# Pacing the row scatters and gathers on the gpsimd queue by the count of finished halves, with later starts for the combine chains

A Trainium2 kernel in raw Bass, reviewed for correctness before it was run.

## The reference

~~~python
import numpy as np
import jax
import jax.numpy as jnp
def _softmax(x, axis=-1):
    return jax.nn.softmax(x, axis=axis)
def _gelu(x):
    return jax.nn.gelu(x, approximate=True)
def _silu(x):
    return jax.nn.silu(x)
def _sigmoid(x):
    return jax.nn.sigmoid(x)
def _layernorm(x, axis=-1, eps=1e-05):
    m = jnp.mean(x, axis=axis, keepdims=True)
    v = jnp.var(x, axis=axis, keepdims=True)
    return (x - m) / jnp.sqrt(v + eps)
def _scatter_add(tgt, idx, src, axis=0):
    return tgt.at[idx].add(src)
def _segment_sum(src, seg, n):
    return jax.ops.segment_sum(src, seg, n)
kernel_name = 'mk_macaron_d1_jaxref_r8_cd50b3'
def setup_inputs(seed: int=0):
    np.random.seed(seed)
    _w = jnp.asarray
    def _L0_attn_setup():
        import jax, jax.numpy as jnp
        import numpy as np
        B, S, D = (4, 256, 128)
        def _wkv(k, v, time_decay, u):
            w = -jnp.exp(time_decay)
            b, s, d = k.shape
            aa = jnp.zeros((b, d), k.dtype)
            bb = jnp.zeros((b, d), k.dtype)
            pp = jnp.full((b, d), -1e+30, k.dtype)
            def step(carry, kv):
                aa, bb, pp = carry
                kk, vv = kv
                ww = u + kk
                p = jnp.maximum(pp, ww)
                e1 = jnp.exp(pp - p)
                e2 = jnp.exp(ww - p)
                out = (e1 * aa + e2 * vv) / (e1 * bb + e2)
                ww2 = w + pp
                p2 = jnp.maximum(ww2, kk)
                e1b = jnp.exp(ww2 - p2)
                e2b = jnp.exp(kk - p2)
                return ((e1b * aa + e2b * vv, e1b * bb + e2b, p2), out)
            _, outs = jax.lax.scan(step, (aa, bb, pp), (k.transpose(1, 0, 2), v.transpose(1, 0, 2)))
            return outs.transpose(1, 0, 2)
        key = jax.random.key(seed)
        ks = jax.random.split(key, 10)
        s = 0.02
        return {'x': jax.random.normal(ks[0], (B, S, D), jnp.float32), 'time_mix_k': jax.random.uniform(ks[1], (1, 1, D), jnp.float32), 'time_mix_v': jax.random.uniform(ks[2], (1, 1, D), jnp.float32), 'time_mix_r': jax.random.uniform(ks[3], (1, 1, D), jnp.float32), 'time_decay': jax.random.normal(ks[4], (D,), jnp.float32) * 0.1, 'time_first': jax.random.normal(ks[5], (D,), jnp.float32) * 0.1, 'Wk': jax.random.normal(ks[6], (D, D), jnp.float32) * s, 'Wv': jax.random.normal(ks[7], (D, D), jnp.float32) * s, 'Wr': jax.random.normal(ks[8], (D, D), jnp.float32) * s, 'Wo': jax.random.normal(ks[9], (D, D), jnp.float32) * s}
    _L0_attn_in = _L0_attn_setup()
    def _L0_ffn_setup():
        import jax, jax.numpy as jnp
        import numpy as np
        TOP_K = 2
        key = jax.random.key(seed)
        ks = jax.random.split(key, 5)
        B, T, D, F, E = (4, 256, 128, 512, 8)
        s = 0.02
        return {'x': jax.random.normal(ks[0], (B, T, D), jnp.float32), 'gate_w': jax.random.normal(ks[1], (D, E), jnp.float32) * s, 'w1': jax.random.normal(ks[2], (E, D, F), jnp.float32) * s, 'w3': jax.random.normal(ks[3], (E, D, F), jnp.float32) * s, 'w2': jax.random.normal(ks[4], (E, F, D), jnp.float32) * s}
    _L0_ffn_in = _L0_ffn_setup()
    _d = {'L0_attn_x': _L0_attn_in['x'], 'L0_attn_time_mix_k': _L0_attn_in['time_mix_k'], 'L0_attn_time_mix_v': _L0_attn_in['time_mix_v'], 'L0_attn_time_mix_r': _L0_attn_in['time_mix_r'], 'L0_attn_time_decay': _L0_attn_in['time_decay'], 'L0_attn_time_first': _L0_attn_in['time_first'], 'L0_attn_Wk': _L0_attn_in['Wk'], 'L0_attn_Wv': _L0_attn_in['Wv'], 'L0_attn_Wr': _L0_attn_in['Wr'], 'L0_attn_Wo': _L0_attn_in['Wo'], 'L0_ffn_gate_w': _L0_ffn_in['gate_w'], 'L0_ffn_w1': _L0_ffn_in['w1'], 'L0_ffn_w3': _L0_ffn_in['w3'], 'L0_ffn_w2': _L0_ffn_in['w2']}
    _x0 = _d['L0_attn_x']
    _d['L0_attn_x'] = jax.random.normal(jax.random.fold_in(jax.random.key(seed), 1), (8, 512, 128), dtype=_x0.dtype)
    del _x0
    return _d
def reference(L0_attn_x, L0_attn_time_mix_k, L0_attn_time_mix_v, L0_attn_time_mix_r, L0_attn_time_decay, L0_attn_time_first, L0_attn_Wk, L0_attn_Wv, L0_attn_Wr, L0_attn_Wo, L0_ffn_gate_w, L0_ffn_w1, L0_ffn_w3, L0_ffn_w2):
    def _L0_attn_ref(x, time_mix_k, time_mix_v, time_mix_r, time_decay, time_first, Wk, Wv, Wr, Wo):
        import jax, jax.numpy as jnp
        import numpy as np
        B, S, D = (4, 256, 128)
        def _wkv(k, v, time_decay, u):
            w = -jnp.exp(time_decay)
            b, s, d = k.shape
            aa = jnp.zeros((b, d), k.dtype)
            bb = jnp.zeros((b, d), k.dtype)
            pp = jnp.full((b, d), -1e+30, k.dtype)
            def step(carry, kv):
                aa, bb, pp = carry
                kk, vv = kv
                ww = u + kk
                p = jnp.maximum(pp, ww)
                e1 = jnp.exp(pp - p)
                e2 = jnp.exp(ww - p)
                out = (e1 * aa + e2 * vv) / (e1 * bb + e2)
                ww2 = w + pp
                p2 = jnp.maximum(ww2, kk)
                e1b = jnp.exp(ww2 - p2)
                e2b = jnp.exp(kk - p2)
                return ((e1b * aa + e2b * vv, e1b * bb + e2b, p2), out)
            _, outs = jax.lax.scan(step, (aa, bb, pp), (k.transpose(1, 0, 2), v.transpose(1, 0, 2)))
            return outs.transpose(1, 0, 2)
        shifted = jnp.concatenate([jnp.zeros_like(x[:, :1, :]), x[:, :-1, :]], axis=1)
        xk = x * time_mix_k + shifted * (1.0 - time_mix_k)
        xv = x * time_mix_v + shifted * (1.0 - time_mix_v)
        xr = x * time_mix_r + shifted * (1.0 - time_mix_r)
        k = jnp.einsum('bsd,ed->bse', xk, Wk)
        v = jnp.einsum('bsd,ed->bse', xv, Wv)
        r = jax.nn.sigmoid(jnp.einsum('bsd,ed->bse', xr, Wr))
        wkv = _wkv(k, v, time_decay, time_first)
        out = jnp.einsum('bsd,ed->bse', r * wkv, Wo)
        return out
    def _L0_ffn_ref(x, gate_w, w1, w3, w2):
        import jax, jax.numpy as jnp
        import numpy as np
        TOP_K = 2
        logits = jnp.einsum('btd,de->bte', x, gate_w)
        probs = jax.nn.softmax(logits, axis=-1)
        expert_weights, expert_indices = jax.lax.top_k(probs, TOP_K)
        expert_weights = expert_weights / expert_weights.sum(-1, keepdims=True)
        E = w1.shape[0]
        out = jnp.zeros_like(x)
        for i in range(E):
            wi = jnp.where(expert_indices == i, expert_weights, 0.0).sum(-1)
            h = jax.nn.silu(jnp.einsum('btd,df->btf', x, w1[i])) * jnp.einsum('btd,df->btf', x, w3[i])
            out = out + jnp.einsum('btf,fd->btd', h, w2[i]) * wi[..., None]
        return out
    x = L0_attn_x
    x = x + 0.5 * _L0_ffn_ref(_layernorm(x, axis=-1), L0_ffn_gate_w, L0_ffn_w1, L0_ffn_w3, L0_ffn_w2)
    x = x + _L0_attn_ref(_layernorm(x, axis=-1), L0_attn_time_mix_k, L0_attn_time_mix_v, L0_attn_time_mix_r, L0_attn_time_decay, L0_attn_time_first, L0_attn_Wk, L0_attn_Wv, L0_attn_Wr, L0_attn_Wo)
    x = x + 0.5 * _L0_ffn_ref(_layernorm(x, axis=-1), L0_ffn_gate_w, L0_ffn_w1, L0_ffn_w3, L0_ffn_w2)
    return x
_drawn_inputs = setup_inputs
def setup_inputs(seed=0):
    import zlib
    import numpy as np
    out = dict(_drawn_inputs(seed))
    spreads = {}
    factors = {'L0_attn_time_mix_k': 8.0,
     'L0_attn_time_mix_v': 8.0,
     'L0_attn_time_mix_r': 8.0,
     'L0_attn_time_decay': 8.0,
     'L0_attn_time_first': 8.0,
     'L0_attn_Wk': 8.0,
     'L0_attn_Wv': 4.048,
     'L0_attn_Wr': 8.0,
     'L0_attn_Wo': 4.162,
     'L0_ffn_gate_w': 7.76,
     'L0_ffn_w1': 6.832,
     'L0_ffn_w3': 6.801,
     'L0_ffn_w2': 6.792}
    for name, (base, spread) in spreads.items():
        noise = np.random.default_rng([zlib.crc32(name.encode()), seed]).standard_normal(out[name].shape)
        drawn = base * np.exp(spread * noise) if base else spread * noise
        out[name] = jnp.asarray(drawn.astype(out[name].dtype))
    for name, factor in factors.items():
        out[name] = (out[name] * factor).astype(out[name].dtype)
    return out
~~~

## The kernel before

This version passed the check below.

Parts that the change does not touch are left out, as marked.

~~~python
from collections import Counter, namedtuple
from contextlib import ExitStack
import concourse.bass as bass
from concourse import mybir
ALU = mybir.AluOpType
ACT = mybir.ActivationFunctionType
AX = mybir.AxisListType
F32 = mybir.dt.float32
F16 = mybir.dt.float16
BF16 = mybir.dt.bfloat16
I32 = mybir.dt.int32
U8 = mybir.dt.uint8
P = 128
B, S, D = 8, 512, 128
E, F, TOPK = 8, 512, 2
FC = F // P
JU = S // P
UNITS = (3, 3, 2)
GROUPS = len(UNITS)
U0 = tuple(sum(UNITS[:g]) for g in range(GROUPS))
UG = max(UNITS)
JG = UG * JU
T = 256
TH = T // P
NT = tuple((u * S * TOPK + E * (T - 1)) // T for u in UNITS)
RUNS = 2 * GROUPS
START = tuple(sum(NT[q % GROUPS] for q in range(r)) for r in range(RUNS + 1))
TILES = START[RUNS]
HALVES = 2 * TILES
EPS = 1e-5
WS = 64.0
MAGIC = 0x5F3759DF
NEG = -1e30
BIG = 3e38
WRING = 4
XSLOTS = 3
SLOTS = 2
RING = 2 * SLOTS
LOOPED = 168
NORM = [("stats", 0), ("rsqrt", 1), ("norm", 2), ("hi", 3), ("lo", 4), ("turn", 4), ("xnT", 5), ("logits", 6),
        ("keep", 7)]
MIX = [("combine", 0), ("mstats", 1), ("mrsqrt", 2), ("mnorm", 3), ("hi_m", 4), ("lo_m", 5), ("turn_m", 6),
       ("xT", 7), ("pk", 8), ("k", 9), ("pv", 9), ("v", 10), ("pr", 10), ("peak", 10), ("gaps", 11), ("r", 11),
       ("exps", 12), ("exps2", 12), ("sum_a", 14), ("sum_b", 15), ("weigh", 16), ("total", 17), ("divide", 18),
       ("divide2", 19), ("att", 20), ("out", 21), ("add", 22)]
CHOOSE = [("pick", 0), ("pick2", 1), ("count", 2), ("place", 3), ("place2", 4), ("scatter", 5), ("tiles", 5),
          ("weights", 6)]
MIX_DONE = [step for step, _ in MIX].index("att") + 1
HOLDS = [("turn", "A", "xnT"), ("turn_m", "A", "xT"), ("pv", "A", "v"), ("out", "A", "add"), ("count", "A", "place2"),
         ("logits", "B", "keep"), ("pk", "B", "k"), ("pr", "B", "r"), ("count", "B", "place"),
         ("norm", "xn", "lo"), ("mnorm", "xn", "lo_m"), ("xnT", "xnT", "keep"), ("pick", "routing", "weights"),
         ("peak", "gaps", "exps2"), ("exps", "exps", "total"), ("sum_a", "sums", "att")]
COST = {"dve": {"combine": 1.5, "stats": 1.2, "mstats": 1.2, "rsqrt": 1.5, "mrsqrt": 1.5, "norm": 1.3, "mnorm": 1.3,
                "lo": 0.6, "lo_m": 0.6, "peak": 1.2, "gaps": 1.4, "sum_a": 1.2, "sum_b": 1.2, "weigh": 1.2,
                "total": 1.2, "divide": 1.5, "divide2": 1.7, "att": 1.5, "add": 0.6, "pick": 1.3, "pick2": 1.3,
                "place": 2.2, "place2": 1.2, "tiles": 0.8, "weights": 0.9},
        "act": {"hi": 0.5, "hi_m": 0.5, "xnT": 0.5, "keep": 0.2, "xT": 1.0, "k": 0.5, "v": 0.5, "r": 0.5,
                "exps": 1.7, "exps2": 1.7, "count": 2.6}}
ROOM = {"dve": 2.9, "act": 4}
Chain = namedtuple("Chain", "steps run unit start follows done")
def make_plan():
    chains = []
    def chain(steps, run, b, first, follows=()):
        chains.append(Chain(steps, run, b, first, list(follows), []))
        return chains[-1]
    def route(run, normed):
        chain(CHOOSE, run, 0, 0, normed)
    for run in range(1, GROUPS):
        route(run, [chain(NORM, run, b, 0) for b in range(UNITS[run])])
    for g in range(GROUPS):
        stored = 2 * START[g + 1] + 2
        mixed = [chain(MIX, g, b, stored + 3 + 4 * b) for b in range(UNITS[g])]
        route(GROUPS + g, [chain(NORM, GROUPS + g, b, 0, [mixed[b]]) for b in range(UNITS[g])])
    for g in range(GROUPS - 1):
        stored = 2 * START[GROUPS + g + 1] + 2
        for b in range(UNITS[g]):
            chain([("combine", 0), ("write", 3)], GROUPS + g, b, stored + 3 + 4 * b)
    first = range(UNITS[0])
    plan = [(-1, "stats", 0, b) for b in first] + [(-1, "rsqrt", 0, 0)]
    plan += [(-1, "norm", 0, b) for b in first]
    plan += [(-1, step, 0, b) for b in first for step in ("turn", "xnT", "logits", "keep")]
    plan += [(-1, "hi", 0, b) for b in first] + [(-1, "pick", 0, 0), (-1, "pick2", 0, 0), (-1, "count", 0, 0)]
    plan += [(-1, "lo", 0, b) for b in first]
    plan += [(-1, step, 0, 0) for step, _ in CHOOSE[3:]]
    held = {}
    for half in range(HALVES):
        load, wanted = Counter(), set()
        for g in range(RUNS - 1):
            if half == 2 * START[g + 1] + 2:
                plan += [(half, "gather", g, b) for b in range(UNITS[g % GROUPS])]
        for k, (steps, run, b, start, follows, done) in enumerate(chains):
            lane = [c for c in chains[:k] if c.steps is steps]
            while len(done) < len(steps):
                step, at = steps[len(done)]
                due = done[-1] + at - steps[len(done) - 1][1] if done else start
                takes = [what for name, what, _ in HOLDS if name == step]
                frees = [what for _, what, name in HOLDS if name == step]
                if (half < due or any(len(c.done) <= len(done) for c in lane[-1:])
                        or any(len(c.done) < len(c.steps) or c.done[-1] >= half for c in follows)):
                    break
                if wanted & set(takes):
                    break
                if any(held.get(what) is not None for what in takes if what not in frees):
                    wanted.update(takes)
                    break
                if (step == "xT" and any(c.done and len(c.done) < MIX_DONE for c in lane[:-1])
                        or step == "keep" and any(len(c.done) < 2 or c.done[1] >= half for c in chains
                                                  if c.steps is CHOOSE and c.run < run)
                        or any(load[eng] and load[eng] + COST[eng].get(step, 0) > ROOM[eng] for eng in COST
                               if step in COST[eng])):
                    break
                for what in frees:
                    held[what] = None
                for what in takes:
                    held[what] = k
                for eng in COST:
                    load[eng] += COST[eng].get(step, 0)
                done.append(half)
                plan.append((half, step, run, b))
    assert all(len(c.done) == len(c.steps) for c in chains)
    last = [(HALVES, step, RUNS - 1, b) for step in ("gather", "combine", "write") for b in range(UNITS[-1])]
    return plan + last
PLAN = make_plan()
def count(steps, upto):
    order = [p[1:] for p in PLAN if p[1] in steps]
    return order.index(upto) + 1
def wait(eng, sem, value):
    if not isinstance(value, int) or value > 0:
        eng.wait_ge(sem, value)
def in_order(eng, half, step, halves, before_halves=None):
    for _, name, run, b in (p for p in PLAN if p[0] < 0):
        step(name, run, b)
    if before_halves:
        before_halves()
    for n in range(LOOPED):
        half(n, n % RING)
        for _, name, run, b in (p for p in PLAN if p[0] == n):
            step(name, run, b)
    at = LOOPED
    stops = sorted({-(-p[0] // RING) * RING for p in PLAN if LOOPED <= p[0] < HALVES} | {halves})
    for stop in stops:
        if stop > at:
            with eng.Fori(at // RING, stop // RING) as i:
                for k in range(RING):
                    half(i * RING + k, k)
            at = stop
        for _, name, run, b in (p for p in PLAN if LOOPED <= p[0] < HALVES and -(-p[0] // RING) * RING == stop):
            step(name, run, b)
def last_steps(step):
    for _, name, run, b in (p for p in PLAN if p[0] == HALVES):
        step(name, run, b)
def macaron_kernel(nc, x, channel_vecs, att_w, gate, w1, w3, w2, out):
    with ExitStack() as ctx:
        def sb(name, shape, dt=F32):
            return ctx.enter_context(nc.sbuf_tensor(name, shape, dt))
        def ps(name, shape, dt=F32):
            return ctx.enter_context(nc.psum_tensor(name, shape, dt))
        def sem(name):
            return ctx.enter_context(nc.semaphore(name))
        rows_in = [nc.dram_tensor(f"rows_in{g}", (NT[g] * T, 2 * D), F16, kind="Internal").ap() for g in range(GROUPS)]
        rows_out = [nc.dram_tensor(f"rows_out{g}", (NT[g] * T, D), F32, kind="Internal").ap() for g in range(GROUPS)]
        xres = sb("xres", [P, B * JU, D])
        up_w = sb("up_w", [P, E, 4, F], F16)
        down_w = sb("down_w", [P, E, FC, D])
        stage_w = sb("stage_w", [P, 2, WRING, F])
        gate_w = sb("gate_w", [P, E])
        att_raw = sb("att_raw", [P, 4, D])
        qkv_f = sb("qkv_f", [P, 6, D])
        qkv_w = sb("qkv_w", [P, 6, 2, D], F16)
        vecs = sb("vecs", [P, 5])
        omix = sb("omix", [P, 3])
        wdec = sb("wdec", [P, 2])
        wfull = sb("wfull", [P, S])
        ident = sb("ident", [P, P])
        ident16 = sb("ident16", [P, P], F16)
        upper = sb("upper", [P, P], BF16)
        ones16 = sb("ones16", [P, P], BF16)
        zrow = sb("zrow", [P, 2 * D], F16)
        e_desc = sb("e_desc", [P, JG, E])
        t_iota = sb("t_iota", [P, max(NT), E])
        stats = sb("stats", [P, JU, 6])
        mv = sb("mv", [P, B, JU, 2])
        var = sb("var", [P, B, JU])
        bits = sb("bits", [P, B, JU], I32)
        rstd = sb("rstd", [P, B, JU])
        nwt = sb("nwt", [P, B, JU])
        xn = sb("xn", [P, XSLOTS, JU, D])
        parts = sb("parts", [P, B * JU, 2 * D], F16)
        xnT = sb("xnT", [P, S])
        logit = sb("logit", [P, JG, E])
        rt = [sb(f"rt{i}", [P, JG, E]) for i in range(3)]
        pick = [sb(f"pick{i}", [P, JG, E]) for i in range(2)]
# ... lines 193 to 211 left out
        yrow = sb("yrow", [P, SLOTS, TH, D])
        yg = sb("yg", [P, UG, TOPK, JU, D])
        xT = sb("xT", [P, 2, 2, S + 2], F16)
        kk = sb("kk", [P, 2, S])
# ... lines 216 to 244 left out
        s_uplo = sem("up_lo_made")
        s_qf = sem("qkv_folded")
        s_qhi = sem("qkv_hi_made")
        s_qlo = sem("qkv_lo_made")
        s_wexp = sem("decay_exp_made")
        s_chain = sem("dve_chain")
        s_xn = sem("xn_made")
        s_hi = sem("parts_hi_made")
        s_lo = sem("parts_lo_made")
        s_afull = sem("bankA_full")
        s_aread = sem("bankA_read")
        s_bfull = sem("bankB_full")
        s_bread = sem("bankB_read")
        s_chosen = sem("chosen_made")
        s_ed = sem("gap_exp_made")
        s_slots = sem("slots_made")
        s_eid = sem("tile_experts_made")
        s_scat = [sem(f"scattered{g}") for g in range(GROUPS)]
        s_rin = [sem(f"tile_in{i}") for i in range(SLOTS)]
        s_turn = sem("tile_turned")
        s_rT = sem("tile_copied")
        s_up = sem("up_done")
        s_sil = sem("silu_done")
        s_h = sem("h_made")
        s_y = sem("down_done")
        s_yrow = sem("y_copied")
        s_yst = [sem(f"y_stored{i}") for i in range(SLOTS)]
        s_gat = [sem(f"gathered{b}") for b in range(UG)]
        s_comb = sem("combined")
        s_min = sem("minmax_made")
        s_exp = sem("exps_made")
        s_sums = sem("sums_made")
        s_att = sem("att_made")
        s_out = sem("out_stored")
        block = ctx.enter_context(nc.Block())
        A_STEPS = ("turn", "turn_m", "pv", "out", "count")
        B_STEPS = ("logits", "pk", "pr", "count")
        NORMS = ("norm", "mnorm")
        SPLITS = {"norm": "hi", "mnorm": "hi_m"}
        def units(run, b):
            u = U0[run % GROUPS] + b
            return u, slice(u * JU, (u + 1) * JU)
        def tile_of(n, k):
            return (n - k) // 2 + k // 2, k // 2
        def xn_slot(name, run, b):
            return (count(NORMS, (name, run, b)) - 1) % XSLOTS
        @block.sync
        def _(sp):
            xv = x.rearrange("b (j p) d -> p (b j) d", p=P)
            ov = out.rearrange("b (j p) d -> p (b j) d", p=P)
            for u in range(UNITS[0]):
                sp.dma_start(xres[:, u * JU:(u + 1) * JU, :], xv[:, u * JU:(u + 1) * JU, :]).then_inc(s_x[0], 16)
            sp.dma_start(gate_w[:], gate).then_inc(s_small, 16)
            sp.dma_start(vecs[:], channel_vecs).then_inc(s_small, 16)
            sp.dma_start(att_raw[:], att_w).then_inc(s_small, 16)
            def fill(g):
                sp.dma_start(rows_in[g].rearrange("(p r) c -> p r c", p=P),
                             zrow[:, None, :].to_broadcast([P, NT[g] * TH, 2 * D])).then_inc(s_fill[g], 16)
            sp.wait_ge(s_zrow, 1)
            fill(0)
            def stage(k, e):
                for n, a in enumerate((w1, w3)):
                    sp.dma_start(stage_w[:, n, k, :], a[bass.ds(e, 1), :, :].rearrange("e d f -> d (e f)")
                                 ).then_inc(s_stage[k], 16)
            for k in range(WRING):
                stage(k, k)
            sp.dma_start(down_w[:], w2.rearrange("e (c p) d -> p e c d", p=P)).then_inc(s_w2, 16)
            for g in range(1, GROUPS):
                js = slice(U0[g] * JU, (U0[g] + UNITS[g]) * JU)
                sp.dma_start(xres[:, js, :], xv[:, js, :]).then_inc(s_x[g], 16)
                fill(g)
            for e in range(WRING, E):
                sp.wait_ge(s_uplo, e - WRING + 1)
                stage(e % WRING, e)
            def rows(tensors, t):
                run = max(r for r in range(RUNS) if START[r] <= t)
                i = t - START[run]
                return tensors[run % GROUPS][i * T:(i + 1) * T, :].rearrange("(h p) c -> p h c", p=P)
            def load(t):
                if t in START:
                    run = START.index(t)
                    sp.wait_ge(s_scat[run % GROUPS], 16 * TOPK * JU * UNITS[run % GROUPS] * (run // GROUPS + 1))
                wait(sp, s_turn, t - SLOTS + 1)
                sp.dma_start(rin[:, t % SLOTS, :, :], rows(rows_in, t)).then_inc(s_rin[t % SLOTS], 16)
            def store(t):
                sp.wait_ge(s_yrow, t + 1)
                sp.dma_start(rows(rows_out, t), yrow[:, t % SLOTS, :, :]).then_inc(s_yst[t % SLOTS], 16)
            def step(name, run, b):
                if name == "write":
                    u, js = units(run, b)
                    sp.wait_ge(s_comb, count(("combine",), ("combine", run, b)))
                    sp.dma_start(ov[:, js, :], xres[:, js, :]).then_inc(s_out, 16)
            for t in range(SLOTS):
                load(t)
            for t in range(TILES + 1):
                if t + SLOTS < TILES:
                    load(t + SLOTS)
                if t >= 1:
                    store(t - 1)
                for _, name, run, b in (p for p in PLAN if p[0] in (2 * t, 2 * t + 1)):
                    step(name, run, b)
            sp.wait_ge(s_out, 16 * B)
        @block.gpsimd
        def _(pool):
            pool.memset(ident[:], 0.0).then_inc(s_const, 1)
            pool.memset(upper[:], 0.0).then_inc(s_const, 1)
            pool.wait_ge(s_const, 2)
            pool.affine_select(out=ident[:], in_=ident[:], compare_op=ALU.not_equal, fill=1.0, base=0,
                               pattern=[[-1, P]], channel_multiplier=1).then_inc(s_const, 1)
            pool.affine_select(out=upper[:], in_=upper[:], compare_op=ALU.is_ge, fill=1.0, base=0,
                               pattern=[[-1, P]], channel_multiplier=1).then_inc(s_const, 1)
            pool.wait_ge(s_const, 4)
            pool.tensor_copy(ident16[:], ident[:]).then_inc(s_const, 1)
            pool.iota(e_desc[:], [[0, JG], [-1, E]], E, 0, allow_small_or_imprecise_dtypes=True).then_inc(s_const, 1)
            pool.iota(t_iota[:], [[1, max(NT)], [0, E]], 0, 0, allow_small_or_imprecise_dtypes=True).then_inc(s_const, 1)
            for _, name, run, b in PLAN:
                g = run % GROUPS
                if name == "scatter":
                    pool.wait_ge(s_slots, run + 1)
                    pool.wait_ge(s_lo, max(count(("lo", "lo_m"), ("lo", run, i)) for i in range(UNITS[g])))
                    if run < GROUPS:
                        pool.wait_ge(s_fill[g], 16)
                    for j in range(U0[g] * JU, (U0[g] + UNITS[g]) * JU):
                        for c in range(TOPK):
                            pool.indirect_dma_start(
                                rows_in[g][:], bass.IndirectOffsetOnAxis(ap=slot[:, c, j:j + 1], axis=0),
                                parts[:, j, :], None).then_inc(s_scat[g], 16)
                if name == "gather":
                    _, js = units(run, b)
                    if b == 0:
                        for k in range(SLOTS):
                            pool.wait_ge(s_yst[k], 16 * len(range(k, START[run + 1], SLOTS)))
                    before = [p[1:] for p in PLAN if p[1] == "gather" and p[3] == b]
                    if before.index((name, run, b)):
                        _, last_run, _ = before[before.index((name, run, b)) - 1]
                        pool.wait_ge(s_comb, count(("combine",), ("combine", last_run, b)))
                    for j in range(JU):
                        for c in range(TOPK):
                            pool.indirect_dma_start(
                                yg[:, b, c, j, :], None, rows_out[g][:],
                                bass.IndirectOffsetOnAxis(ap=slot[:, c, js.start + j:js.start + j + 1], axis=0)
                            ).then_inc(s_gat[b], 16)
        @block.scalar
        def _(act):
            act.wait_ge(s_small, 16 * 3)
            act.activation(wdec[:, 0:1], vecs[:, 3:4], ACT.Exp).then_inc(s_wexp, 1)
            def split_weights():
                with act.Fori(0, E // WRING) as i:
                    for k in range(WRING):
                        act.wait_ge(s_stage[k], 32 * i + 32)
                        act.activation(up_w[:, bass.ds(i * WRING + k, 1), 0::2, :].rearrange("p e a f -> p (e a) f"),
                                       stage_w[:, :, k, :], ACT.Copy, scale=WS).then_inc(s_uphi, 1)
                act.wait_ge(s_qf, 1)
                act.activation(qkv_w[:, :, 0, :], qkv_f[:], ACT.Copy, scale=WS).then_inc(s_qhi, 1)
            def copy_T(t, slot, halves_done=0):
                act.wait_ge(s_turn, t + 1)
                wait(act, s_up, halves_done)
                act.activation(rT[:, slot, :, :], pT[:], ACT.Copy).then_inc(s_rT, 1)
            def copy_y(t, slot, rounds):
                act.wait_ge(s_y, 2 * t + 2)
                wait(act, s_yst[slot], 16 * rounds)
                act.activation(yrow[:, slot, :, :], py[:], ACT.Copy).then_inc(s_yrow, 1)
            def half(n, k):
                t, slot = tile_of(n, k)
                if k % 2 == 0 and not (isinstance(n, int) and n == HALVES - 2):
                    copy_T(t + 1, (slot + 1) % SLOTS, n)
                act.wait_ge(s_up, n + 1)
                act.activation(sil[:, k % 2, :], pa[k % 2][:], ACT.Silu, scale=1.0 / WS).then_inc(s_sil, 1)
                if k % 2 and not (isinstance(n, int) and n == 1):
                    copy_y(t - 1, (slot - 1) % SLOTS, (n - k - (RING if k == 1 else 0)) // RING)
            def step(name, run, b):
                u, js = units(run, b)
                me = (name, run, b)
                if name in ("hi", "hi_m"):
                    src = ("norm" if name == "hi" else "mnorm", run, b)
                    act.wait_ge(s_xn, count(NORMS, src))
                    act.activation(parts[:, js, 0:D], xn[:, xn_slot(*src), :, :], ACT.Copy).then_inc(s_hi, 1)
                if name == "xnT":
                    act.wait_ge(s_afull, count(A_STEPS, ("turn", run, b)))
                    wait(act, s_bfull, count(("xnT",), me) and last_logits(run, b))
                    act.activation(xnT[:], bkA[:], ACT.Copy).then_inc(s_aread, 1)
                if name == "keep":
                    act.wait_ge(s_bfull, count(B_STEPS, ("logits", run, b)))
                    wait(act, s_chosen, run)
                    act.activation(logit[:, b * JU:(b + 1) * JU, :],
                                   bkB[:, 0:JU * E].rearrange("p (j e) -> p j e", e=E), ACT.Copy).then_inc(s_bread, 1)
                if name == "count":
                    act.wait_ge(s_chosen, run + 1)
                    jg = JU * UNITS[run % GROUPS]
                    act.activation(ed[:, 0, 0:jg], ed[:, 1, 0:jg], ACT.Exp).then_inc(s_ed, 1)
                if name == "xT":
                    act.wait_ge(s_afull, count(A_STEPS, ("turn_m", run, b)))
                    act.activation(xT[:, u % 2, :, 2:S + 2], bkA[:].bitcast(F16).rearrange("p (h s) -> p h s", h=2),
                                   ACT.Copy).then_inc(s_aread, 1)
                if name == "k":
                    act.wait_ge(s_bfull, count(B_STEPS, ("pk", run, b)))
                    wait(act, s_att, count(("att",), ("att", run, b)) - 2)
                    act.activation(kk[:, u % 2, :], bkB[:], ACT.Copy, scale=1.0 / WS).then_inc(s_bread, 1)
                if name == "v":
                    act.wait_ge(s_afull, count(A_STEPS, ("pv", run, b)))
                    act.activation(vv[:, u % 2, :], bkA[:], ACT.Copy, scale=0.5 / WS).then_inc(s_aread, 1)
                if name == "r":
                    act.wait_ge(s_bfull, count(B_STEPS, ("pr", run, b)))
                    act.activation(tr[:, u % 2, :], bkB[:], ACT.Tanh, scale=0.5 / WS).then_inc(s_bread, 1)
                if name == "exps":
                    act.wait_ge(s_min, count(("gaps",), ("gaps", run, b)))
                    wait(act, s_sums, count(("total",), ("total", run, b)) - 1)
                    act.activation(e1[:], mn[:], ACT.Exp)
                if name == "exps2":
                    act.activation(e2[:], mxx[:], ACT.Exp, scale=-1.0).then_inc(s_exp, 1)
            def last_logits(run, b):
                i = count(("logits",), ("logits", run, b))
                order = [p[1:] for p in PLAN if p[1] == "logits"]
                return count(B_STEPS, order[i - 2]) if i >= 2 else 0
            in_order(act, half, step, before_halves=lambda: (split_weights(), copy_T(0, 0)), halves=HALVES - RING)
            for n in range(HALVES - RING, HALVES):
                half(n, n % RING)
            copy_y(TILES - 1, (TILES - 1) % SLOTS, (TILES - 1) // SLOTS)
        @block.vector
        def _(dve):
            chained = [0]
            def link(ins):
                chained[0] += 1
                ins.then_inc(s_chain, 1)
                dve.wait_ge(s_chain, chained[0])
            dve.memset(zrow[:], 0.0).then_inc(s_zrow, 1)
            dve.memset(ones16[:], 1.0)
            dve.memset(one_s[:], 1.0)
            dve.memset(pp[:, 0:1], NEG)
            dve.memset(aa[:, 0:1], 0.0)
            dve.memset(bb[:, 0:1], 0.0)
            dve.memset(wfull[:], 0.0)
            dve.memset(teid[:], 0.0)
            link(dve.memset(xT[:, :, :, 0:2], 0.0))
            def statistics(run, b):
                u, js = units(run, b)
                for j in range(JU):
                    ins = dve.bn_stats(stats[:, j, :], xres[:, js, :][:, j, :])
                link(ins)
                for j in range(JU):
                    ins = dve.bn_aggr(mv[:, u, j, :], stats[:, j, :])
                link(ins)
            def rsqrt(bs):
                v, r, w = var[:, bs, :], rstd[:, bs, :], nwt[:, bs, :]
                link(dve.tensor_scalar(v, mv[:, bs, :, 1], EPS, None, ALU.add))
                link(dve.tensor_scalar(bits[:, bs, :], v.bitcast(I32), 1, None, ALU.logical_shift_right))
                link(dve.tensor_scalar(r.bitcast(I32), bits[:, bs, :], -1.0, float(MAGIC), ALU.mult, ALU.add))
                for _ in range(3):
                    link(dve.tensor_tensor(w, r, r, ALU.mult))
                    link(dve.scalar_tensor_tensor(w, w, -0.5, v, ALU.mult, ALU.mult))
                    link(dve.scalar_tensor_tensor(r, w, 1.5, r, ALU.add, ALU.mult))
            def normalise(name, run, b):
                u, js = units(run, b)
                i, at = count(NORMS, (name, run, b)), xn_slot(name, run, b)
                if i > XSLOTS:
                    order = [p[1:] for p in PLAN if p[1] in NORMS]
                    old, orun, ob = order[i - XSLOTS - 1]
                    dve.wait_ge(s_hi, count(("hi", "hi_m"), (SPLITS[old], orun, ob)))
# ... lines 503 to 516 left out
            def pick_expert(run, c):
                g = run % GROUPS
                jg = JU * UNITS[g]
                lg, masked, first, picked = logit[:, 0:jg, :], rt[0][:, 0:jg, :], rt[1][:, 0:jg, :], pick[c][:, 0:jg, :]
                def per_token(v):
                    return v[:, 0:jg, None].to_broadcast([P, jg, E])
                if c == 0:
                    dve.wait_ge(s_const, 7)
                    dve.wait_ge(s_bread, max(count(B_STEPS, ("logits", run, b)) for b in range(UNITS[g])))
                src = masked if c else lg
                link(dve.tensor_reduce(mx[c][:, 0:jg], src, AX.X, ALU.max))
# ... lines 528 to 538 left out
            def place(run):
                g = run % GROUPS
                jg = JU * UNITS[g]
                cnt_f, run_f = cnt[:, 0:E * jg], run_s[:, 0:E * jg]
                cnt_e, run_e = (v.rearrange("p (e j) -> p e j", e=E) for v in (cnt_f, run_f))
# ... lines 544 to 557 left out
            def place2(run):
                g = run % GROUPS
                jg = JU * UNITS[g]
                js = slice(U0[g] * JU, U0[g] * JU + jg)
                run_e = run_s[:, 0:E * jg].rearrange("p (e j) -> p e j", e=E)
                dve.wait_ge(s_afull, count(A_STEPS, ("count", run, 0)))
                dve.tensor_tensor(rt[0][:, 0:jg, :], bkA[:, 0:jg * E].rearrange("p (j e) -> p j e", e=E),
                                  run_e.rearrange("p e j -> p j e"), ALU.add).then_inc(s_aread, 1)
                dve.wait_ge(s_aread, count(A_STEPS, ("count", run, 0)))
                for c in range(TOPK):
                    link(dve.tensor_tensor(rt[1 + c][:, 0:jg, :], rt[0][:, 0:jg, :], pick[c][:, 0:jg, :], ALU.mult))
                for c in range(TOPK):
                    link(dve.tensor_reduce(slotf[:, c, 0:jg], rt[1 + c][:, 0:jg, :], AX.X, ALU.add))
                dve.tensor_copy(slot[:, :, js], slotf[:, :, 0:jg]).then_inc(s_slots, 1)
# ... lines 572 to 581 left out
            def expert_weights(run):
                g = run % GROUPS
                jg = JU * UNITS[g]
                js = slice(U0[g] * JU, U0[g] * JU + jg)
                dve.wait_ge(s_ed, run + 1)
                link(dve.tensor_scalar(mx[0][:, 0:jg], ed[:, 0, 0:jg], 2.0, 2.0, ALU.mult, ALU.add))
# ... lines 588 to 590 left out
            def weights():
# ... lines 592 to 611 left out
                dve.scalar_tensor_tensor(qkv_w[:, :, 1, :], qkv_f[:], WS, qkv_w[:, :, 0, :],
                                         ALU.mult, ALU.subtract).then_inc(s_qlo, 1)
            def half(n, k):
                dve.wait_ge(s_sil, n + 1)
                wait(dve, s_y, n - RING + 1)
                dve.tensor_tensor(h[:, k, :, :].rearrange("p c t -> p (c t)"), sil[:, k % 2, :], pb[k % 2][:],
                                  ALU.mult).then_inc(s_h, 1)
            def combine(run, b):
                g, (u, js) = run % GROUPS, units(run, b)
                runs = [p[2] for p in PLAN if p[1] == "gather" and p[3] == b]
                dve.wait_ge(s_gat[b], 16 * TOPK * JU * (runs.index(run) + 1))
                for c in range(TOPK):
                    for j in range(JU):
                        xj = xres[:, js, :][:, j, :]
# ... lines 626 to 629 left out
                ins.then_inc(s_comb, 1)
                dve.wait_ge(s_comb, count(("combine",), ("combine", run, b)))
            def step(name, run, b):
                u, _ = units(run, b)
                k, v, r = kk[:, u % 2, :], vv[:, u % 2, :], tr[:, u % 2, :]
                if name == "combine":
                    combine(run, b)
                if name in ("stats", "mstats"):
                    if name == "stats" and run < GROUPS:
                        dve.wait_ge(s_x[run], 16 * (UNITS[0] if run == 0 else 1))
                    statistics(run, b)
                if name in ("rsqrt", "mrsqrt"):
                    rsqrt(slice(u, u + 1) if name == "mrsqrt" or run else slice(0, UNITS[0]))
                if name in NORMS:
                    normalise(name, run, b)
# ... lines 645 to 692 left out
                if name == "add":
# ... lines 694 to 698 left out
                    dve.wait_ge(s_aread, at)
            in_order(dve, half, step, before_halves=weights, halves=HALVES)
            last_steps(step)
        @block.tensor
        def _(pe):
# ... lines 704 to 723 left out
            def down(n, k, e):
                pe.wait_ge(s_h, n + 1)
                if k % 2 == 0:
                    wait(pe, s_yrow, tile_of(n, k)[0])
# ... lines 728 to 736 left out
            def load_expert(t, slot):
                both = pe.value_load(eid[0:1, bass.ds(t, 1)], min_val=0, max_val=E * E - 1)
                experts[slot] = pe.snap(both % E, min_val=0, max_val=E - 1)
                return both
            def half(n, k):
                t, slot = tile_of(n, k)
                looped = not isinstance(n, int)
                if not looped and k % 2 == 0 and t in START:
                    pe.wait_ge(s_eid, START.index(t) + 1)
                if k % 2 == 0 and not (looped and k == 2):
                    both = load_expert(t, slot)
                    if looped or n == HALVES - RING:
                        experts[-1] = pe.snap(both // E, min_val=0, max_val=E - 1)
                if k % 2 == 0:
                    pe.wait_ge(s_rT, t + 1)
                wait(pe, s_h, n - 1)
                up_chunk(k, 0, experts[slot])
                if k % 2 == 0 and not (isinstance(n, int) and n == HALVES - 2):
                    turn_tile(t + 1, (slot + 1) % SLOTS)
                up_chunk(k, 1, experts[slot]).then_inc(s_up, 1)
# ... lines 757 to 772 left out
            def step(name, run, b):
# ... lines 774 to 791 left out
                if name == "count":
                    pe.wait_ge(s_chosen, run + 1)
                    cols = UNITS[run % GROUPS] * JU * E
                    cv = chosen[:].rearrange("p j e -> p (j e)")[:, 0:cols]
                    pe.matmul(bkB[:, 0:cols], ones16[:], cv, start=True, stop=True).then_inc(s_bfull, 1)
# ... lines 797 to 819 left out
            def weights_in():
                turn_tile(0, 0)
                pe.wait_ge(s_uplo, E)
                pe.wait_ge(s_w2, 16)
            in_order(pe, half, step, before_halves=weights_in, halves=HALVES - RING)
            for n in range(HALVES - RING, HALVES):
                half(n, n % RING)
            for n in range(HALVES - 2, HALVES):
                down(n, n % RING, experts[(TILES - 1) % SLOTS])
def kernel(L0_attn_x, L0_attn_time_mix_k, L0_attn_time_mix_v, L0_attn_time_mix_r, L0_attn_time_decay,
# ... lines 830 to 846 left out
    args = [nc.dram_tensor(f"in_{n}", a.shape, mybir.dt.from_np(a.dtype), kind="ExternalInput").ap()
            for n, a in arrays.items()]
    out = nc.dram_tensor("out_0", (B, S, D), F32, kind="ExternalOutput").ap()
# ... lines 850 to 853 left out
~~~

## The change

The indirect DMAs that scatter token rows to expert tiles and gather results back were issued in one burst per run. They are now spread out: before each DMA the gpsimd queue waits on `s_h`, so that `PER_HALF` DMAs go out per finished half-tile. Chains that consume a gather start two halves later (`stored + 5 + 4 * b`), so that the vector engine does not stall on rows still being fetched.

~~~diff
--- before.py
+++ after.py
@@ -36,8 +36,9 @@
 XSLOTS = 3
 SLOTS = 2
 RING = 2 * SLOTS
 LOOPED = 168
+PER_HALF = 2
 NORM = [("stats", 0), ("rsqrt", 1), ("norm", 2), ("hi", 3), ("lo", 4), ("turn", 4), ("xnT", 5), ("logits", 6),
         ("keep", 7)]
 MIX = [("combine", 0), ("mstats", 1), ("mrsqrt", 2), ("mnorm", 3), ("hi_m", 4), ("lo_m", 5), ("turn_m", 6),
        ("xT", 7), ("pk", 8), ("k", 9), ("pv", 9), ("v", 10), ("pr", 10), ("peak", 10), ("gaps", 11), ("r", 11),
@@ -68,14 +69,14 @@
     for run in range(1, GROUPS):
         route(run, [chain(NORM, run, b, 0) for b in range(UNITS[run])])
     for g in range(GROUPS):
         stored = 2 * START[g + 1] + 2
-        mixed = [chain(MIX, g, b, stored + 3 + 4 * b) for b in range(UNITS[g])]
+        mixed = [chain(MIX, g, b, stored + 5 + 4 * b) for b in range(UNITS[g])]
         route(GROUPS + g, [chain(NORM, GROUPS + g, b, 0, [mixed[b]]) for b in range(UNITS[g])])
     for g in range(GROUPS - 1):
         stored = 2 * START[GROUPS + g + 1] + 2
         for b in range(UNITS[g]):
-            chain([("combine", 0), ("write", 3)], GROUPS + g, b, stored + 3 + 4 * b)
+            chain([("combine", 0), ("write", 3)], GROUPS + g, b, stored + 5 + 4 * b)
     first = range(UNITS[0])
     plan = [(-1, "stats", 0, b) for b in first] + [(-1, "rsqrt", 0, 0)]
     plan += [(-1, "norm", 0, b) for b in first]
     plan += [(-1, step, 0, b) for b in first for step in ("turn", "xnT", "logits", "keep")]
@@ -356,17 +357,21 @@
             pool.wait_ge(s_const, 4)
             pool.tensor_copy(ident16[:], ident[:]).then_inc(s_const, 1)
             pool.iota(e_desc[:], [[0, JG], [-1, E]], E, 0, allow_small_or_imprecise_dtypes=True).then_inc(s_const, 1)
             pool.iota(t_iota[:], [[1, max(NT)], [0, E]], 0, 0, allow_small_or_imprecise_dtypes=True).then_inc(s_const, 1)
-            for _, name, run, b in PLAN:
+            def paced(half, n):
+                if 0 <= half < HALVES:
+                    pool.wait_ge(s_h, half + n // PER_HALF)
+            for half, name, run, b in PLAN:
                 g = run % GROUPS
                 if name == "scatter":
                     pool.wait_ge(s_slots, run + 1)
                     pool.wait_ge(s_lo, max(count(("lo", "lo_m"), ("lo", run, i)) for i in range(UNITS[g])))
                     if run < GROUPS:
                         pool.wait_ge(s_fill[g], 16)
                     for j in range(U0[g] * JU, (U0[g] + UNITS[g]) * JU):
                         for c in range(TOPK):
+                            paced(half, (j - U0[g] * JU) * TOPK + c)
                             pool.indirect_dma_start(
                                 rows_in[g][:], bass.IndirectOffsetOnAxis(ap=slot[:, c, j:j + 1], axis=0),
                                 parts[:, j, :], None).then_inc(s_scat[g], 16)
                 if name == "gather":
@@ -379,8 +384,9 @@
                         _, last_run, _ = before[before.index((name, run, b)) - 1]
                         pool.wait_ge(s_comb, count(("combine",), ("combine", last_run, b)))
                     for j in range(JU):
                         for c in range(TOPK):
+                            paced(half, (b * JU + j) * TOPK + c)
                             pool.indirect_dma_start(
                                 yg[:, b, c, j, :], None, rows_out[g][:],
                                 bass.IndirectOffsetOnAxis(ap=slot[:, c, js.start + j:js.start + j + 1], axis=0)
                             ).then_inc(s_gat[b], 16)
~~~

## The check

The check is the build for the chip, then a run in the instruction-level simulator with its race detector on. The run must end, and the outputs must be finite and agree with the reference within bounds. The ways it can end:

A. it passes
B. a data race: two accesses to the same memory (SBUF, PSUM or DRAM) that nothing orders, a PSUM bank conflict among them
C. a semaphore race: a wait that different increments can meet, or an increment or clear that is not ordered with a wait and can change what the wait sees
D. deadlock or hang: instructions wait on each other for ever, whether the build finds the cycle, the simulator stops, or the run times out
E. NaN or inf turns up in an output or on the way
F. wrong values: finite, but they differ from the reference by more than the check allows
G. a read of memory that was never written or still holds another tile's data, or an access out of bounds
H. the build refuses the kernel: no space, an operand or instruction that the hardware rules do not allow, or a check of the builder such as low-precision accumulation
I. the chip stops the program with an error

## The review, before the run

**Sizes.** `NT` = (19, 19, 15), so `START` = 0, 19, 38, 53, 72, 91, 106 and `HALVES` = 212. `s_h` rises by one per half on DVE; after half n it is n+1. The new waits add no writer and no reset, so they cannot be met by a wrong increment.

**Gathers.** For unit b the last wait is `half + 4b + 3`. Its combine is planned no earlier than `half + 5 + 4b`, when `s_h` is already at least `half + 4b + 6` in the unrolled part. In the looped part (after 168) a step runs at the next multiple of `RING`, where `s_h` is at least its planned half. Both are safe. The last gathers sit at `HALVES` and are not paced.

**Buffers.** `parts`, `slot`, `yg` and the row tensors keep their old ordering, because consumers still wait for full `s_scat` and `s_gat` counts. Issuing later inside that window adds no race. Shapes, operands and arithmetic are untouched.

**Scatters of runs 1 and 2.** Tracing `make_plan`, run 1 scatters at half 18, so its last wait is 29. Tile 19 is first needed in half 36, which is safe. Run 2 scatters at 24, has 16 DMAs and ends at 31, before the gather at 40. Safe.

**Scatter of run 3: the least trustworthy place.** What the scatter feeds also gates `s_h`.
- SP `load(53)` waits for every scatter of run 3: `sp.wait_ge(s_scat[run % GROUPS], 16 * TOPK * JU * UNITS[...] * (run // GROUPS + 1))`, which is 768.
- PE turns tile 53 within half 104 (`turn_tile(t + 1, ...)` with t = 52), before `up_chunk(k, 1, ...).then_inc(s_up, 1)`. The body of `turn_tile` is not shown, but it must wait for the loaded tile.
- ACT's silu and DVE's product for half 104 need that `s_up`. Without tile 53, `s_h` therefore stops at 104.

The scatter has 24 DMAs, so the last two (n = 22, 23) wait for `half + 11`. The plan must place it at 93 or earlier.

A lower bound on its half follows from the plan's own rules, even with no load delays:
- `stored` is 2·19+2 = 40, so unit 0's combine is at 45 or later and its `att`, offset 20, at 65 or later.
- Unit 2's `xT` is held while `any(c.done and len(c.done) < MIX_DONE for c in lane[:-1])`, which means until unit 0's `att`. So `xT` is at 65 or later, and `add`, 15 offsets on, at 80 or later.
- NORM of unit 2 follows that chain strictly, so `stats` is at 81 or later and `keep` at 88 or later.
- CHOOSE follows strictly, so `pick` is at 89 or later and `scatter` at 94 or later.

Stepping through the loads, holds and `ROOM` gives exactly 94. The DMAs for j = 11 then wait for `s_h` ≥ 105, while `s_h` cannot pass 104.

The cycle closes as follows: Pool waits on DVE's `s_h`; DVE on ACT's `s_sil`; ACT on PE (`s_turn`, `s_up`); PE on SP's load of tile 53; SP on Pool's last two scatters. The run stops for ever.

Before the change the same bound was 92 with no pacing, so all 24 scatters could be issued without further halves.

Run 4 has the same window (stored 78, tile 72 needed in half 142). Its bound is 132, so it would wait for 143 against a ceiling of 142 and stall too. Run 5 has only two units and a longer window.

The waits are legal instructions, so a build refusal is unlikely. Nothing earlier in the run should produce NaN, wrong values or a race.

Chances: A 4%, B 1%, C 1%, D 91%, E 0.5%, F 1%, G 0.5%, H 0.5%, I 0.5%.

Forecast: D

## The result

The version deadlocked.

~~~text
DeadlockException: Deadlock detected!
simulate(): machine quiescent with 5 timeline(s) still parked — deadlock:
  core 0 I-1077: parked on SemWait { wait: SyncWait { sync_type: semaphore, id: 141, ant_name: Some("h_made"), wait_mode: sem_ge_imm, wait_value: Some(105), wait_reg: None }, receive_overhead_ns: 8 }
  core 0 I-11154: parked on SemWait { wait: SyncWait { sync_type: semaphore, id: 136, ant_name: Some("tile_in1"), wait_mode: sem_ge_imm, wait_value: Some(432), wait_reg: None }, receive_overhead_ns: 12 }
  core 0 I-2309: parked on SemWait { wait: SyncWait { sync_type: semaphore, id: 137, ant_name: Some("tile_turned"), wait_mode: sem_ge_imm, wait_value: Some(54), wait_reg: None }, receive_overhead_ns: 4 }
  core 0 I-293: parked on SemWait { wait: SyncWait { sync_type: semaphore, id: 132, ant_name: Some("scattered0"), wait_mode: sem_ge_imm, wait_value: Some(768), wait_reg: None }, receive_overhead_ns: 0 }
  core 0 I-4590: parked on SemWait { wait: SyncWait { sync_type: semaphore, id: 140, ant_name: Some("silu_done"), wait_mode: sem_ge_imm, wait_value: Some(105), wait_reg: None }, receive_overhead_ns: 11 }
  Core 0: PL waits for DVE, DVE waits for ACT, ACT waits for PE, PE waits for SP, SP waits for PL.
  The program has branches, so an instruction said to be still to come may never run.
  Core 0: PL is stuck at I-1077 (RegisterMove, just before kernel.py:374): h_made (Sem141) is 104 and must be >= 105. DVE I-4591 (TensorTensor, kernel.py:623) would add 1, but comes 1 instruction after I-4590, where DVE is stuck; 83 more instructions would add to it.
  Core 0: DVE is stuck at I-4590 (EventSemaphore, just before kernel.py:623): silu_done (Sem140) is 104 and must be >= 105. ACT I-2312 (Activation, kernel.py:418) would add 1, but comes 2 instructions after I-2309, where ACT is stuck; 87 more instructions would add to it.
  Core 0: ACT is stuck at I-2309 (EventSemaphore, just before kernel.py:408): tile_turned (Sem137) is 53 and must be >= 54. PE I-11158 (Matmult, kernel.py:719) would add 1, but comes 4 instructions after I-11154, where PE is stuck; 42 more instructions would add to it.
  Core 0: PE is stuck at I-11154 (EventSemaphore, just before kernel.py:719): tile_in1 (Sem136) is 416 and must be >= 432. SP I-294 (DMACopy, kernel.py:329) would add 16, but comes 1 instruction after I-293, where SP is stuck; 26 more instructions would add to it.
  ... the rest is left out
~~~

## The repair

A later version passed the same check. Against the failing version:

~~~diff
--- before.py
+++ after.py
@@ -352,31 +352,31 @@
             pool.wait_ge(s_const, 2)
             pool.affine_select(out=ident[:], in_=ident[:], compare_op=ALU.not_equal, fill=1.0, base=0,
                                pattern=[[-1, P]], channel_multiplier=1).then_inc(s_const, 1)
             pool.affine_select(out=upper[:], in_=upper[:], compare_op=ALU.is_ge, fill=1.0, base=0,
                                pattern=[[-1, P]], channel_multiplier=1).then_inc(s_const, 1)
             pool.wait_ge(s_const, 4)
             pool.tensor_copy(ident16[:], ident[:]).then_inc(s_const, 1)
             pool.iota(e_desc[:], [[0, JG], [-1, E]], E, 0, allow_small_or_imprecise_dtypes=True).then_inc(s_const, 1)
             pool.iota(t_iota[:], [[1, max(NT)], [0, E]], 0, 0, allow_small_or_imprecise_dtypes=True).then_inc(s_const, 1)
-            def paced(half, n):
+            def paced(half, n, last=HALVES):
                 if 0 <= half < HALVES:
-                    pool.wait_ge(s_h, half + n // PER_HALF)
+                    pool.wait_ge(s_h, min(half + n // PER_HALF, last))
             for half, name, run, b in PLAN:
                 g = run % GROUPS
                 if name == "scatter":
                     pool.wait_ge(s_slots, run + 1)
                     pool.wait_ge(s_lo, max(count(("lo", "lo_m"), ("lo", run, i)) for i in range(UNITS[g])))
                     if run < GROUPS:
                         pool.wait_ge(s_fill[g], 16)
                     for j in range(U0[g] * JU, (U0[g] + UNITS[g]) * JU):
                         for c in range(TOPK):
-                            paced(half, (j - U0[g] * JU) * TOPK + c)
+                            paced(half, (j - U0[g] * JU) * TOPK + c, 2 * START[run] - 6)
                             pool.indirect_dma_start(
                                 rows_in[g][:], bass.IndirectOffsetOnAxis(ap=slot[:, c, j:j + 1], axis=0),
                                 parts[:, j, :], None).then_inc(s_scat[g], 16)
                 if name == "gather":
                     _, js = units(run, b)
                     if b == 0:
                         for k in range(SLOTS):
                             pool.wait_ge(s_yst[k], 16 * len(range(k, START[run + 1], SLOTS)))
                     before = [p[1:] for p in PLAN if p[1] == "gather" and p[3] == b]
~~~

## Which parts matter

Each of these was run through the same check:

- only the part of the repair at lines 361 to 363 (from `def paced(half, n):`) of the failing version: deadlocked, as before

## Why

**The lines.** The change puts `pool.wait_ge(s_h, half + n // PER_HALF)` in front of every scatter DMA except those of run 0, which are planned at half -1 and are not paced. The target grows with the DMA's number and has no ceiling. `s_h` counts halves finished by DVE, and that count itself depends on the scatter being complete.

**The ceiling.** `NT` is (19, 19, 15), so `START[3]` is 53, and tile 53 is the first tile of run 3. In code order:
- SP's `load(53)` first waits for `s_scat[0]` at 16·2·4·3·2 = 768, and only then issues the tile's DMA.
- PE in half 104 (t = 52) runs `turn_tile(t + 1, ...)` before the up chunk that ends in `.then_inc(s_up, 1)`.
- ACT in half 104 runs `copy_T(t + 1, ...)` before the `Silu` of that half.
- DVE in half 104 waits for that `Silu`, then raises `s_h` to 105.

Without tile 53, `s_h` therefore stops at 104.

**The demand.** Run 3 has 24 scatters, so its last two wait for `half + 11`. The plan's offsets bound that half:
- `stored` is 40, so unit 0's `combine` is at 45 or later and its `att` at 65 or later.
- Unit 2's `xT` may not precede that `att`, so its `add` is at 80 or later.
- The NORM chain then starts at 81 or later and ends at 88 or later.
- `pick` is at 89 or later and `scatter` at 94 or later.

The last wait is therefore at least 105. Pool's remaining scatters stand after that wait in its code. So Pool waits for DVE, DVE for ACT, ACT for PE, PE for SP, and SP for those scatters.

**The message agrees.** `h_made` is 104 and must be 105, before line 374, which is the scatter. `silu_done` is 104 and must be 105, and `tile_turned` is 53 and must be 54. `tile_in1` is 416 and must be 432, which is the 27th odd-numbered tile, tile 53. SP waits for 768 on `scattered0`.

**Both parts of the change may contribute.** With the old starts (`stored + 3`) the lower bound is 92, and 92 + 11 = 103 is under the ceiling; the planned half itself may be later than the bound. Whether pacing with the old starts passes was not run.

**The repair.** The scatter call now passes `2 * START[run] - 6`, and `paced` takes the smaller of the two targets. For run 3 the cap is 100, a value `s_h` reaches without tile 53. In general `s_h` can reach `2 * (START[run] - 1)` before the run's first tile is needed, so the cap lies four halves below that. The scatters' wait on DVE can then be met without the tiles they feed, and the version with the cap passed.

The part at lines 361 to 363 alone still deadlocks. Its default `last=HALVES` is 212, which lowers none of the waits in question. The cap passed at the scatter call is what does the work, and it needs the new parameter in order to build. The gather call stays uncapped in the version that passed, so it had no part in the fault.

**Not settled.** The message does not print the planned half. A wait of 105 with 1 to 11 added shows only that it lies from 94 to 104. The same arithmetic makes run 4 stall too (132 + 11 = 143 against 142), but the run never got there. A cap of `2 * START[run] - 2` should also suffice; not run. Nothing shows why the margin is 6.

## On a chip

Yes: it would hang on a chip as well, because by the code no timing lets `s_h` pass 104 before tile 53 is loaded, and tile 53 needs the scatters that stand behind the wait for 105. The Trainium skill, "Debugging Trainium Hangs", lists an unsatisfiable set of semaphore waits among the causes of kernel hangs.

## The review in hindsight

The forecast was right, down to the values: 105 wanted, 104 reached, 768 on the scatter semaphore, and the ring Pool, DVE, ACT, PE, SP.

The deciding step was to treat `s_h` as a count with a ceiling and ask what it needs from the scatter itself: "Without tile 53, `s_h` therefore stops at 104." The lower bound from the offsets in `MIX`, `NORM` and `CHOOSE` then put the demand above that ceiling without simulating the planner.

There is a flaw. "Stepping through the loads, holds and `ROOM` gives exactly 94" is asserted with no work shown, and the message does not confirm it, since any planned half from 94 to 104 is consistent with a stop at 105. The argument did not need it, because the bound of 94 was enough. The halves 18 and 24 given for runs 1 and 2 are asserted in the same way.

The review also leaned on the hidden body of `turn_tile`. The printed `copy_T`, with `act.wait_ge(s_turn, t + 1)` ahead of the `Silu`, already shows that half 104 cannot finish before tile 53 is turned; that the turn waits for the load still rests on the hidden body, and the message's wait on `tile_in1` confirms it.

## What to carry to other kernels

When a producer is throttled by a wait on a progress counter, work out the highest value the counter can reach without that producer's output, and compare it with the largest target over all trips. Compute the last trip's target, not the first: here, at the earliest half the plan's rules allow, the last two of 24 DMAs pass the ceiling, by one, and the others do not. Here the version with a cap derived from the first consumer's position passed the check, while a cap parameter left at a default too large to bind changed nothing.
